# First batch's rotary embedding shared between GPSIMD and the Vector engine, with start-up work on the Vector queue reordered

A Trainium2 kernel in raw Bass, reviewed for correctness before it was run.

## The reference

~~~python
import numpy as np
import jax
import jax.numpy as jnp
def _softmax(x, axis=-1):
    return jax.nn.softmax(x, axis=axis)
def _gelu(x):
    return jax.nn.gelu(x, approximate=True)
def _silu(x):
    return jax.nn.silu(x)
def _sigmoid(x):
    return jax.nn.sigmoid(x)
def _layernorm(x, axis=-1, eps=1e-05):
    m = jnp.mean(x, axis=axis, keepdims=True)
    v = jnp.var(x, axis=axis, keepdims=True)
    return (x - m) / jnp.sqrt(v + eps)
def _scatter_add(tgt, idx, src, axis=0):
    return tgt.at[idx].add(src)
def _segment_sum(src, seg, n):
    return jax.ops.segment_sum(src, seg, n)
kernel_name = 'mk_sandwich_d1_jaxref_r4_190b6e'
def setup_inputs(seed: int=0):
    np.random.seed(seed)
    _w = jnp.asarray
    def _L0_attn_setup():
        import jax, jax.numpy as jnp
        import numpy as np
        H = 16
        def rotate_half(x):
            x1 = x[..., ::2]
            x2 = x[..., 1::2]
            return jnp.concatenate((-x2, x1), axis=-1)
        def rope_cache(n, hd):
            freqs = 10000.0 ** (-jnp.arange(0, hd, 2, dtype=jnp.float32) / hd)
            angles = jnp.arange(n, dtype=jnp.float32)[:, None] * freqs
            sin = jnp.sin(angles)
            cos = jnp.cos(angles)
            sin = jnp.stack([sin, sin], axis=-1).reshape(n, hd)
            cos = jnp.stack([cos, cos], axis=-1).reshape(n, hd)
            return (sin, cos)
        key = jax.random.key(seed)
        k1, k2, k3 = jax.random.split(key, 3)
        dim, inner = (256, 256)
        x = jax.random.normal(k1, (2, 512, dim), dtype=jnp.float32)
        w_qkv = jax.random.normal(k2, (dim, 3 * inner), dtype=jnp.float32) * dim ** (-0.5)
        w_out = jax.random.normal(k3, (inner, dim), dtype=jnp.float32) * inner ** (-0.5)
        b_out = jnp.zeros((dim,), dtype=jnp.float32)
        return {'x': x, 'w_qkv': w_qkv, 'w_out': w_out, 'b_out': b_out}
    _L0_attn_in = _L0_attn_setup()
    def _L0_ffn_setup():
        import jax, jax.numpy as jnp
        import numpy as np
        TOP_K = 2
        key = jax.random.key(seed)
        ks = jax.random.split(key, 7)
        B, L, D, H, E, S = (2, 512, 256, 128, 16, 512)
        s = lambda fan_in: (1.0 / np.sqrt(fan_in)).astype(np.float32)
        return {'x': jax.random.normal(ks[0], (B, L, D), jnp.float32), 'gate_w': jax.random.normal(ks[1], (E, D), jnp.float32) * s(D), 'w1': jax.random.normal(ks[2], (E, H, D), jnp.float32) * s(D), 'w2': jax.random.normal(ks[3], (E, D, H), jnp.float32) * s(H), 'sfc1': jax.random.normal(ks[4], (S, D), jnp.float32) * s(D), 'sfc2': jax.random.normal(ks[5], (S, D), jnp.float32) * s(D), 'sfc3': jax.random.normal(ks[6], (D, S), jnp.float32) * s(S)}
    _L0_ffn_in = _L0_ffn_setup()
    _d = {'L0_attn_x': _L0_attn_in['x'], 'L0_attn_w_qkv': _L0_attn_in['w_qkv'], 'L0_attn_w_out': _L0_attn_in['w_out'], 'L0_attn_b_out': _L0_attn_in['b_out'], 'L0_ffn_gate_w': _L0_ffn_in['gate_w'], 'L0_ffn_w1': _L0_ffn_in['w1'], 'L0_ffn_w2': _L0_ffn_in['w2'], 'L0_ffn_sfc1': _L0_ffn_in['sfc1'], 'L0_ffn_sfc2': _L0_ffn_in['sfc2'], 'L0_ffn_sfc3': _L0_ffn_in['sfc3']}
    _x0 = _d['L0_attn_x']
    _d['L0_attn_x'] = jax.random.normal(jax.random.fold_in(jax.random.key(seed), 1), (8, 512, 256), dtype=_x0.dtype)
    del _x0
    return _d
def reference(L0_attn_x, L0_attn_w_qkv, L0_attn_w_out, L0_attn_b_out, L0_ffn_gate_w, L0_ffn_w1, L0_ffn_w2, L0_ffn_sfc1, L0_ffn_sfc2, L0_ffn_sfc3):
    def _L0_attn_ref(x, w_qkv, w_out, b_out):
        import jax, jax.numpy as jnp
        import numpy as np
        H = 16
        def rotate_half(x):
            x1 = x[..., ::2]
            x2 = x[..., 1::2]
            return jnp.concatenate((-x2, x1), axis=-1)
        def rope_cache(n, hd):
            freqs = 10000.0 ** (-jnp.arange(0, hd, 2, dtype=jnp.float32) / hd)
            angles = jnp.arange(n, dtype=jnp.float32)[:, None] * freqs
            sin = jnp.sin(angles)
            cos = jnp.cos(angles)
            sin = jnp.stack([sin, sin], axis=-1).reshape(n, hd)
            cos = jnp.stack([cos, cos], axis=-1).reshape(n, hd)
            return (sin, cos)
        b, n, dim = x.shape
        qkv = x @ w_qkv
        q, k, v = jnp.split(qkv, 3, axis=-1)
        heads = lambda t: t.reshape(b, n, H, -1).transpose(0, 2, 1, 3)
        q, k, v = (heads(q), heads(k), heads(v))
        hd = q.shape[-1]
        sin, cos = rope_cache(n, hd)
        q = q * cos + rotate_half(q) * sin
        k = k * cos + rotate_half(k) * sin
        scale = hd ** (-0.5)
        dots = jnp.einsum('bhid,bhjd->bhij', q, k) * scale
        attn = jax.nn.softmax(dots, axis=-1)
        out = jnp.einsum('bhij,bhjd->bhid', attn, v)
        out = out.transpose(0, 2, 1, 3).reshape(b, n, H * hd)
        return out @ w_out + b_out
    def _L0_ffn_ref(x, gate_w, w1, w2, sfc1, sfc2, sfc3):
        import jax, jax.numpy as jnp
        import numpy as np
        TOP_K = 2
        B, L, D = x.shape
        E = gate_w.shape[0]
        shared = jnp.einsum('bls,ds->bld', jax.nn.silu(jnp.einsum('bld,sd->bls', x, sfc1)) * jnp.einsum('bld,sd->bls', x, sfc2), sfc3)
        logits = jnp.einsum('bld,ed->ble', x, gate_w)
        top_w, top_idx = jax.lax.top_k(logits, TOP_K)
        top_w = jax.nn.softmax(top_w, axis=-1)
        xf = x.reshape(-1, D)
        T = xf.shape[0]
        idx = top_idx.reshape(T, TOP_K)
        wk = top_w.reshape(T, TOP_K)
        dispatch = jnp.zeros((T, E), xf.dtype).at[jnp.arange(T)[:, None], idx].add(wk)
        h = jax.nn.silu(jnp.einsum('td,ehd->teh', xf, w1))
        moe = jnp.einsum('teh,te,edh->td', h, dispatch, w2)
        return moe.reshape(B, L, D) + shared
    x = L0_attn_x
    x = x + _layernorm(_L0_attn_ref(_layernorm(x, axis=-1), L0_attn_w_qkv, L0_attn_w_out, L0_attn_b_out), axis=-1)
    x = x + _layernorm(_L0_ffn_ref(_layernorm(x, axis=-1), L0_ffn_gate_w, L0_ffn_w1, L0_ffn_w2, L0_ffn_sfc1, L0_ffn_sfc2, L0_ffn_sfc3), axis=-1)
    return x
_drawn_inputs = setup_inputs
def setup_inputs(seed=0):
    import zlib
    import numpy as np
    out = dict(_drawn_inputs(seed))
    spreads = {'L0_attn_b_out': (0.0, 0.1)}
    factors = {}
    for name, (base, spread) in spreads.items():
        noise = np.random.default_rng([zlib.crc32(name.encode()), seed]).standard_normal(out[name].shape)
        drawn = base * np.exp(spread * noise) if base else spread * noise
        out[name] = jnp.asarray(drawn.astype(out[name].dtype))
    for name, factor in factors.items():
        out[name] = (out[name] * factor).astype(out[name].dtype)
    return out
~~~

## The kernel before

This version passed the check below.

Parts that the change does not touch are left out, as marked.

~~~python
import concourse.bass as bass
from concourse import mybir
from contextlib import ExitStack
B, N, D, H, HD = 8, 512, 256, 16, 16
P = 128
QT = N // P
DC = D // P
GH = 4
NG = H // GH
EPS = 1e-5
F32 = mybir.dt.float32
F32R = mybir.dt.float32r
ALU = mybir.AluOpType
ACT = mybir.ActivationFunctionType
AX = mybir.AxisListType
def later(count):
    return not isinstance(count, int) or count > 0
def attention(nc, ctx, x_in, w_qkv, cos_in, sin_in, ident_in, rows_in, X, O, ident, ident_r):
    def sb(name, shape, dt=F32):
        return ctx.enter_context(nc.sbuf_tensor(name, shape, dt))
    def ps(name):
        return ctx.enter_context(nc.psum_tensor(name, [P, 512], F32))
    def sem(name):
        return ctx.enter_context(nc.semaphore(name))
    w_raw = sb("w_raw", [P, DC, 3 * D])
    w_hi = sb("w_hi", [P, DC, 3 * D], F32R)
    w_lo = sb("w_lo", [P, DC, 3 * D], F32R)
    cos = sb("cos", [P, QT, HD])
    sin = sb("sin", [P, QT, HD])
    halves = sb("halves", [P, QT])
    zero = sb("zero", [P, D])
# ... lines 32 to 37 left out
    xt_lo = sb("xt_lo", [P, DC, N], F32R)
    qk_raw = [sb(f"qk_raw{i}", [P, 2 * D]) for i in range(2)]
    rope_a = sb("rope_a", [P, 2 * D])
    rope_b = sb("rope_b", [P, 2 * D])
    qk = [sb(f"qk{i}", [P, QT, 2 * D]) for i in range(2)]
    v_aug = [sb(f"v_aug{i}", [P, QT, H, 2 * HD]) for i in range(2)]
    stage_q = [[sb(f"stage_q{g}{p}", [P, QT, P], F32R) for p in range(2)] for g in range(2)]
    stage_k = [sb(f"stage_k{i}", [P, QT, P], F32R) for i in range(2)]
    q_st = [[sb(f"q_st{g}{p}", [P, N], F32R) for p in range(2)] for g in range(2)]
    k_st = [[[sb(f"k_st{g}{p}{a}", [P, N], F32R) for a in range(2)] for p in range(2)] for g in range(2)]
    probs = [[sb(f"probs{h}{k}", [P, N]) for k in range(QT)] for h in range(2)]
    negmax = [sb(f"negmax{p}", [P, QT, 2]) for p in range(2)]
    o_t = sb("o_t", [P, N])
    rden = sb("rden", [P, QT * GH])
    score = [ps(f"score{i}") for i in range(2)]
    natural = [ps(f"natural{i}") for i in range(2)]
    av = ps("av")
    bank_t = ps("bank_t")
    bank_a = ps("bank_a")
    bank_o = ps("bank_o")
    held = [sem(f"held{i}") for i in range(2)]
    zero_done = sem("zero_done")
    filled = sem("filled")
    x_first = sem("x_first")
    x_rest = sem("x_rest")
    w_loaded = sem("w_loaded")
    tables = sem("tables")
    w_hi_done = sem("w_hi_done")
    w_split = sem("w_split")
    consts = sem("consts")
    ones_v = sem("ones_v")
    stats_done = sem("stats_done")
    aggr_done = sem("aggr_done")
    var_done = sem("var_done")
    rstd_done = sem("rstd_done")
    xn_done = sem("xn_done")
    xt_ps = sem("xt_ps")
    xth_done = sem("xth_done")
    xtl_done = sem("xtl_done")
    qk_ps = sem("qk_ps")
    qk_out = sem("qk_out")
    v_ps = sem("v_ps")
    v_done = sem("v_done")
    rope_part = sem("rope_part")
    qk_done = sem("qk_done")
    stage_hi = sem("stage_hi")
    staged = sem("staged")
    tr_ps = sem("tr_ps")
    q_done = sem("q_done")
    k_done = sem("k_done")
    nat_ps = sem("nat_ps")
    max_done = sem("max_done")
    nm_hi = sem("nm_hi")
    nm_done = sem("nm_done")
    mt_ps = sem("mt_ps")
    mt_done = sem("mt_done")
    sc_ps = sem("sc_ps")
    exp_done = sem("exp_done")
    av_ps = sem("av_ps")
    ot_done = sem("ot_done")
    nt_ps = sem("nt_ps")
    rden_done = sem("rden_done")
    on_done = sem("on_done")
    x_v = x_in.rearrange("b (t p) d -> p (b t) d", p=P)
    w_v = w_qkv.rearrange("(c p) n -> p c n", p=P)
    A_JOBS = [("xt", 0), ("xt", 1), ("qk", 0), ("qk", 1), ("qk", 2), ("v", 0), ("qk", 3), ("v", 1)]
    A_PE = dict(zip([(0, 0), (0, 4), (0, 9), (0, 12), (1, 1), (1, 4), (1, 9), (1, 12)], A_JOBS))
    A_OUT = dict(zip([(0, 1), (0, 7), (0, 10), (0, 15), (1, 2), (1, 7), (1, 10), (1, 15)], A_JOBS))
    A_LOW = {(0, 2): 0, (0, 8): 1}
    T_PE = {1: (1, 1, "q"), 4: (1, 1, "k"), 8: (2, 0, "q"), 11: (2, 0, "k")}
    T_OUT = {3: (1, 1, "q", 0), 5: (1, 1, "k", 0), 6: (1, 1, "k", 1), 9: (2, 0, "q", 0), 13: (2, 0, "k", 0), 14: (2, 0, "k", 1)}
    SPLIT, M_PE, M_OUT = {0: (0, 1), 8: (1, 0)}, {2: (0, 1), 10: (1, 0)}, {4: (0, 1), 11: (1, 0)}
    STAGE = {5: (0, "q"), 7: (0, "k"), 12: (1, "q"), 13: (1, "k")}
    NORM_APPLY = {8: 0, 9: 1, 11: 2, 14: 3}
    O_OUT, N_PE, NORMALISE = 2, 5, 6
    def columns(buf, off, n, dt):
        return (buf[:, :, :] if dt == F32R else buf[:, :, :].bitcast(F32)).rearrange(
            "p t (a r) -> p t a r", a=2)[:, :, :, off:off + n]
    def staging(odd, g, p, kind):
        c0 = (kind == "k") * D + (g * GH + 2 * p) * HD
        src = qk[odd][:, :, c0:c0 + 2 * HD].rearrange("p t (a j) -> p t a j", a=2)
        if kind == "q":
            return stage_q[g % 2][p], (0, 32), 16, src
        return stage_k[p], (0, 16), 32, src
    def pairs(engine, batch):
        for b in range(2):
            batch(b, b % 2, b > 0, True)
        with engine.Fori(1, B // 2 - 1) as two:
            for odd in range(2):
                batch(two * 2 + odd, odd, True, True)
        for b in range(B - 2, B):
            batch(b, b % 2, True, b < B - 1)
    def sync_engine(sp):
        sp.dma_start(X[:, 0:QT, :], x_v[:, 0:QT, :]).then_inc(x_first, 16)
        sp.dma_start(w_raw[:, :, :], w_v).then_inc(w_loaded, 16)
        sp.dma_start(ident[:, :], ident_in).then_inc(tables, 16)
        sp.dma_start(cos[:, :, :], cos_in.rearrange("(t p) d -> p t d", p=P)).then_inc(tables, 16)
        sp.dma_start(sin[:, :, :], sin_in.rearrange("(t p) d -> p t d", p=P)).then_inc(tables, 16)
        for b in range(1, B):
            sp.dma_start(X[:, b * QT:(b + 1) * QT, :], x_v[:, b * QT:(b + 1) * QT, :]).then_inc(x_rest, 16)
        sp.wait_ge(zero_done, 1)
        fill = rows_in.rearrange("(n s p) d -> n p s d", n=4, p=P)
        for n in range(4):
            sp.dma_start(fill[n], zero[:, :].unsqueeze(1).broadcast_to([P, fill.shape[2], D])).then_inc(filled, 16)
        sp.wait_ge(filled, 64)
    def gpsimd_engine(pool):
        nc.gpsimd.memset(halves[:, :], -0.5)
        nc.gpsimd.memset(zero[:, :], 0.0).then_inc(zero_done, 1)
        for p in range(2):
            for g in range(2):
                nc.gpsimd.memset(stage_q[g][p][:, :, :].bitcast(F32), 0.0)
            nc.gpsimd.memset(stage_k[p][:, :, :].bitcast(F32), 0.0)
        for i in range(2):
            last = nc.gpsimd.memset(v_aug[i][:, :, :, :], 1.0)
        last.then_inc(ones_v, 1)
        pool.wait_ge(ones_v, 1)
        for p in range(2):
            ones = stage_k[p][:, :, :].bitcast(F32).rearrange("p t (a r) -> p (t a) r", a=2)
            last = nc.gpsimd.memset(ones[:, :, 48:50], 1.0)
        last.then_inc(consts, 1)
        pool.wait_ge(consts, 2)
        def row_scale(b):
            pool.wait_ge(var_done, b + 1)
            if later(b):
                pool.wait_ge(xn_done, b * QT)
            nc.gpsimd.tensor_tensor(rstd[:, :], vareps[:, :], halves[:, :], ALU.pow).then_inc(rstd_done, 1)
        def rope(b, odd, t):
            n = b * QT + t
            heads = lambda a: a.rearrange("p (h d) -> p h d", d=HD)
            src = heads(qk_raw[t % 2][:, :])
            c = cos[:, t, :].unsqueeze(1).broadcast_to([P, 2 * H, HD])
            s_ = sin[:, t, :]
            pool.wait_ge(qk_out, n + 1)
            if later(n):
                pool.wait_ge(qk_done, n)
            nc.gpsimd.tensor_tensor(heads(rope_a[:, :]), src, c, ALU.mult).then_inc(rope_part, 1)
            nc.gpsimd.tensor_tensor(heads(rope_b[:, :])[:, :, 0:8], src[:, :, 1::2],
                                    s_[:, 0:8].unsqueeze(1).broadcast_to([P, 2 * H, 8]), ALU.mult).then_inc(rope_part, 1)
            nc.gpsimd.tensor_tensor(heads(rope_b[:, :])[:, :, 8:16], src[:, :, 0::2],
                                    s_[:, 8:16].unsqueeze(1).broadcast_to([P, 2 * H, 8]), ALU.mult).then_inc(rope_part, 1)
            pool.wait_ge(rope_part, n * 3 + 3)
            nc.gpsimd.tensor_tensor(qk[odd][:, t, :], rope_a[:, :], rope_b[:, :], ALU.add).then_inc(qk_done, 1)
        pool.wait_ge(tables, 48)
        row_scale(0)
        for t in range(QT):
            rope(0, 0, t)
        row_scale(1)
        def batch(b, odd, has_prev, has_next):
            if has_next:
                for t in range(QT):
                    rope(b + 1, 1 - odd, t)
            if not (isinstance(b, int) and b + 2 >= B):
                row_scale(b + 2)
        pairs(pool, batch)
    def scalar_engine(act):
        def evacuate_t(G, gp, p, kind, half):
            if kind == "q":
                act.wait_ge(tr_ps, G * 4 + 2 * p + 1)
                if later(G * 16 + 8 * p - 24):
                    act.wait_ge(sc_ps, G * 16 + 8 * p - 24)
                nc.scalar.copy(q_st[gp][p][:, :], bank_t[:, :]).then_inc(q_done, 1)
            else:
                act.wait_ge(tr_ps, G * 4 + 2 * p + 2)
                rows = slice(64 * half, 64 * half + 64)
                nc.scalar.copy(k_st[gp][p][half][rows, :], bank_t[rows, :]).then_inc(k_done, 1)
        def a_job(b, odd, what, n):
            if what == "xt":
                act.wait_ge(xt_ps, b * DC + n + 1)
                if later(b) and n == 0:
                    act.wait_ge(v_ps, b * 2)
                nc.scalar.copy(xt_hi[:, n, :], bank_a[:, :]).then_inc(xth_done, 1)
            if what == "qk":
                act.wait_ge(qk_ps, b * QT + n + 1)
                if later(b * QT + n - 1):
                    act.wait_ge(qk_done, b * QT + n - 1)
                nc.scalar.copy(qk_raw[n % 2][:, :], bank_a[:, :]).then_inc(qk_out, 1)
            if what == "v":
                act.wait_ge(v_ps, b * 2 + n + 1)
                if later(b * H - H) and n == 0:
                    act.wait_ge(av_ps, b * H - H)
                nc.scalar.copy(v_aug[odd][:, 2 * n:2 * n + 2, :, 0:HD].rearrange("p t h d -> p (t h) d"),
                               bank_a[:, :].rearrange("p (h d) -> p h d", d=HD)).then_inc(v_done, 1)
        def max_job(G, gp, p):
            act.wait_ge(mt_ps, G * 2 + p + 1)
            nc.scalar.copy(q_st[gp][p][:, :], bank_o[:, :]).then_inc(mt_done, 1)
        def out_job(G):
# ... lines 224 to 226 left out
            nc.scalar.copy(o_t[:, :], av[:, :]).then_inc(ot_done, 1)
        act.wait_ge(tables, 48)
        nc.scalar.copy(ident_r[:, :], ident[:, :]).then_inc(w_hi_done, 1)
        act.wait_ge(w_loaded, 16)
# ... lines 231 to 234 left out
        for p in range(2):
            for kind, half in (("q", 0), ("k", 0), ("k", 1)):
                evacuate_t(0, 0, p, kind, half)
        max_job(0, 0, 0)
        for kind, half in (("q", 0), ("k", 0), ("k", 1)):
            evacuate_t(1, 1, 0, kind, half)
        def batch(b, odd, has_prev, has_next):
            for g in range(NG):
                G = b * NG + g
                for i in range(GH):
                    head = b * H + g * GH + i
                    for kt in range(QT):
                        act.wait_ge(sc_ps, head * QT + kt + 1)
                        if kt == 0 and later(head - 1):
                            act.wait_ge(av_ps, head - 1)
                        nc.scalar.activation(probs[i % 2][kt][:, :], score[kt % 2][:, :], ACT.Exp,
                                             scale=HD ** -0.5).then_inc(exp_done, 1)
                        u = i * QT + kt
                        if u == O_OUT and (has_prev or g > 0):
                            out_job(G - 1)
                        if u in T_OUT:
                            ahead, p, kind, half = T_OUT[u]
                            if has_next or g + ahead < NG:
                                evacuate_t(G + ahead, (g + ahead) % 2, p, kind, half)
                        if u in M_OUT:
                            ahead, p = M_OUT[u]
# ... lines 261 to 266 left out
    def vector_engine(dve):
        def norm_stats(b, t):
            dve.sem_inc(held[0], 1)
            nc.vector.bn_stats(stats[:, t, :], X[:, bass.ds(b * QT + t, 1), :].rearrange("p a d -> p (a d)")).then_inc(stats_done, 1)
        def norm_aggregate(b):
            dve.wait_ge(stats_done, b * QT + QT)
            dve.sem_inc(held[0], 1)
            for t in range(QT):
                nc.vector.bn_aggr(meanvar[:, t, :], stats[:, t, :]).then_inc(aggr_done, 1)
            dve.wait_ge(aggr_done, b * QT + QT)
            nc.vector.tensor_scalar_add(vareps[:, :], meanvar[:, :, 1], EPS).then_inc(var_done, 1)
        def norm_apply(b, t):
# ... lines 279 to 282 left out
            nc.vector.tensor_scalar(xn[:, t, :], X[:, bass.ds(b * QT + t, 1), :].rearrange("p a d -> p (a d)"),
                                    meanvar[:, t, 0:1], rstd[:, t:t + 1],
                                    ALU.subtract, ALU.mult).then_inc(xn_done, 1)
        def xt_low(b, c):
            dve.wait_ge(xth_done, b * DC + c + 1)
# ... lines 288 to 293 left out
                dve.wait_ge(nm_done, G * 2 + i // 2 - 1)
            nc.vector.tensor_reduce(negmax[i // 2][:, t, i % 2:i % 2 + 1], natural[t % 2][:, :], AX.X, ALU.max,
                                    negate=True).then_inc(max_done, 1)
        def max_split(G, gp, p):
            dve.wait_ge(max_done, G * 16 + 8 * p + 8)
            place = lambda off, dt: columns(stage_q[gp][p], off, 1, dt).rearrange("p t a r -> p t (a r)")
            nc.vector.tensor_copy(place(48, F32R), negmax[p][:, :, :]).then_inc(nm_hi, 1)
            dve.wait_ge(nm_hi, G * 2 + p + 1)
            nc.vector.tensor_tensor(place(49, F32R), negmax[p][:, :, :], place(48, F32), ALU.subtract).then_inc(nm_done, 1)
        def stage(b, odd, g, p, kind):
            G = b * NG + g
            buf, his, lo, src = staging(odd, g, p, kind)
            if kind == "q":
                if g == 0 and p == 0:
                    dve.wait_ge(qk_done, b * QT + QT)
                if later((G - 2) * 2 + p + 1):
                    dve.wait_ge(mt_ps, (G - 2) * 2 + p + 1)
                    dve.sem_inc(held[0], 1)
                    nc.vector.memset(columns(buf, 48, 2, F32), 0.0)
            elif later((G - 1) * 4 + 2 * p + 2):
                dve.wait_ge(tr_ps, (G - 1) * 4 + 2 * p + 2)
            nc.vector.tensor_copy(columns(buf, his[0], HD, F32R), src).then_inc(stage_hi, 1)
            nc.vector.tensor_copy(columns(buf, his[1], HD, F32R), src)
            dve.wait_ge(stage_hi, G * 4 + 2 * p + (kind == "k") + 1)
            nc.vector.tensor_tensor(columns(buf, lo, HD, F32R), src, columns(buf, his[0], HD, F32), ALU.subtract).then_inc(staged, 1)
        def normalise(b, g):
            G = b * NG + g
            dve.wait_ge(nt_ps, G + 1)
            view = bank_o[:, :].rearrange("p (t i) -> p t i", i=2 * HD)
            nc.vector.reciprocal(rden[:, :], view[:, :, HD]).then_inc(rden_done, 1)
            dve.wait_ge(rden_done, G + 1)
            nc.vector.tensor_tensor(
                O[:, bass.ds(b * QT, QT), g * GH * HD:(g + 1) * GH * HD].rearrange("p t (i j) -> p t i j", i=GH),
                view[:, :, 0:HD].rearrange("p (t i) j -> p t i j", t=QT),
                rden[:, :].rearrange("p (t i) -> p t i", t=QT).unsqueeze(3).broadcast_to([P, QT, GH, HD]),
                ALU.mult).then_inc(on_done, 1)
        for g in range(2):
            for p in range(2):
                nc.vector.memset(k_st[g][p][0][64:128, :].bitcast(F32), 0.0)
                last = nc.vector.memset(k_st[g][p][1][0:64, :].bitcast(F32), 0.0)
        last.then_inc(consts, 1)
        dve.wait_ge(x_first, 16)
        for t in range(QT):
            norm_stats(0, t)
        norm_aggregate(0)
        dve.wait_ge(w_hi_done, 2)
        nc.vector.tensor_tensor(w_lo[:, :, :], w_raw[:, :, :], w_hi[:, :, :].bitcast(F32),
                                ALU.subtract).then_inc(w_split, 1)
        for t in range(QT):
            norm_apply(0, t)
        for c in range(DC):
            xt_low(0, c)
        dve.wait_ge(consts, 2)
        for g in range(2):
            for p in range(2):
                for kind in "qk":
                    stage(0, 0, g, p, kind)
        for i in range(GH):
            if i == 2:
                max_split(0, 0, 0)
            for t in range(QT):
                row_max(0, i, t)
        dve.wait_ge(x_rest, 16 * (B - 1))
        for t in range(QT):
            norm_stats(1, t)
        norm_aggregate(1)
        for t in range(QT):
            norm_apply(1, t)
        def batch(b, odd, has_prev, has_next):
            for g in range(NG):
                G = b * NG + g
                ahead = has_next or g < NG - 1
                for i in range(GH):
                    for kt in range(QT):
                        u = i * QT + kt
                        if ahead:
                            row_max(G + 1, i, kt)
                        if u in SPLIT and (SPLIT[u][0] == 0 or ahead):
                            max_split(G + SPLIT[u][0], (g + SPLIT[u][0]) % 2, SPLIT[u][1])
                        if (g, u) in A_LOW and has_next:
                            xt_low(b + 1, A_LOW[g, u])
                        if u == NORMALISE and g > 0:
                            normalise(b, g - 1)
                        if u == NORMALISE and g == 0 and has_prev:
                            normalise(b - 1, NG - 1)
                        if u in STAGE:
                            if g < 2:
                                stage(b, odd, g + 2, *STAGE[u])
                            elif has_next:
                                stage(b + 1, 1 - odd, g - 2, *STAGE[u])
                        if g == NG - 1 and not (isinstance(b, int) and b + 2 >= B):
                            if 1 <= u < 1 + QT:
                                norm_stats(b + 2, u - 1)
                            if u == 1 + QT:
                                norm_aggregate(b + 2)
                            if u in NORM_APPLY:
                                norm_apply(b + 2, NORM_APPLY[u])
        pairs(dve, batch)
        normalise(B - 1, NG - 1)
    def tensor_engine(pe):
        def a_job(b, what, n):
            if what == "xt":
# ... lines 396 to 404 left out
                return
            if what == "qk":
                if n == 0:
                    pe.wait_ge(xtl_done, b * DC + DC)
                elif n == QT - 1:
                    pe.wait_ge(v_done, b * 2 + 1)
                else:
                    pe.wait_ge(qk_out, b * QT + n)
                tiles, cols, width = [n], slice(0, 2 * D), 2 * D
            else:
                pe.wait_ge(qk_out, b * QT + 3 + n)
                tiles, cols, width = [2 * n, 2 * n + 1], slice(2 * D, 3 * D), D
            terms = [(k, t, c, x, w) for k, t in enumerate(tiles) for c in range(DC)
                     for x, w in ((xt_lo, w_hi), (xt_hi, w_lo), (xt_hi, w_hi))]
            for j, (k, t, c, x, w) in enumerate(terms):
                last = nc.tensor.matmul(bank_a[:, k * width:(k + 1) * width], x[:, c, t * P:(t + 1) * P], w[:, c, cols],
                                        start=j == 0, stop=j == len(terms) - 1, skip_group_check=True)
            last.then_inc(qk_ps if what == "qk" else v_ps, 1)
        def t_job(G, gp, p, kind):
            if kind == "q":
                pe.wait_ge(staged, G * 4 + 2 * p + 1)
                if later(G * 2 + p):
                    pe.wait_ge(k_done, (G * 2 + p) * 2)
                src = stage_q[gp][p]
            else:
                pe.wait_ge(staged, G * 4 + 2 * p + 2)
                pe.wait_ge(q_done, G * 2 + p + 1)
                src = stage_k[p]
            for t in range(QT):
                last = nc.tensor.matmul(bank_t[:, t * P:(t + 1) * P], src[:, t, :], ident_r[:, :], start=True, stop=True)
            last.then_inc(tr_ps, 1)
        def natural_scores(G, gp, i, t):
# ... lines 437 to 459 left out
        def attend(b, odd, hl, kt):
# ... lines 461 to 465 left out
            if hl == 0 and kt == 0:
                pe.wait_ge(v_done, b * 2 + 2)
            last = nc.tensor.matmul(av[32 * i:32 * i + 32, :], v_aug[odd][:, kt, hl, :], probs[hl % 2][kt][:, :],
                                    start=kt == 0, stop=kt == QT - 1)
            if kt == QT - 1:
# ... lines 471 to 473 left out
        for what, n in A_JOBS:
            if (what, n) == ("qk", 0):
                pe.wait_ge(w_split, 1)
            a_job(0, what, n)
        for p in range(2):
            for kind in "qk":
                t_job(0, 0, p, kind)
        for i in range(GH):
            for t in range(QT):
                natural_scores(0, 0, i, t)
            if i == 2:
                m_job(0, 0, 0)
        for kind in "qk":
            t_job(1, 1, 0, kind)
        def batch(b, odd, has_prev, has_next):
            for g in range(NG):
                G = b * NG + g
# ... lines 491 to 531 left out
NT = B * QT
E, HID = 16, 128
S = 512
SC = S // P
U32 = mybir.dt.uint32
TILES = 2 * NT + E
class Chain:
    def __init__(self, engine, semaphore, per):
        self.engine, self.semaphore, self.per, self.round, self.n = engine, semaphore, per, 0, 0
    def start(self, round_):
        self.round, self.n = round_, 0
    def step(self, instruction):
        self.n += 1
        instruction.then_inc(self.semaphore, 1)
        self.engine.wait_ge(self.semaphore, self.round * self.per + self.n)
def for_rows(engine, row):
    row(0)
    with engine.Fori(1, B) as b:
        row(b)
def run_block(nc, sync=None, gpsimd=None, scalar=None, vector=None, tensor=None):
# ... lines 552 to 564 left out
def feed_forward(nc, ctx, w_out, b_out, gate_t, experts_t, iota_in, upper_in, steps_in, rows128_in, rows_in, rows_out, out, X, O, ident):
    def sb(name, shape, dt=F32):
        return ctx.enter_context(nc.sbuf_tensor(name, shape, dt))
    def sem(name):
        return ctx.enter_context(nc.semaphore(name))
# ... lines 570 to 572 left out
    ALL = S3 + SC * D
    CHUNK = ALL // B
# ... lines 575 to 596 left out
    PORTIONS = [(0, CHUNK // P // 2), (CHUNK // P // 2, CHUNK // P - CHUNK // P // 2)]
# ... lines 598 to 601 left out
    def in_row(b):
        return not isinstance(b, int) or 0 <= b < B
    def row_steps(engine, step):
        for s in range(4):
            step(s)
        with engine.Fori(4, B - 1) as s:
            step(s)
        for s in range(B - 1, B + 3):
            step(s)
    with ExitStack() as sub:
        psem = lambda name: sub.enter_context(nc.semaphore("p_" + name))
        sbt = lambda name, shape, dt=F32: sub.enter_context(nc.sbuf_tensor("p_" + name, shape, dt))
        bank = lambda name, shape: sub.enter_context(nc.psum_tensor("p_" + name, shape, F32))
# ... lines 615 to 627 left out
        first_row = sbt("first_row", [P, P], F32R)
        heads = sbt("heads", [P, QT, D])
        x2 = sbt("x2", [P, QT, D])
        ta_hi, ta_lo, tc_hi, tc_lo = (sbt(x, [P, DC, N], F32R) for x in ("ta_hi", "ta_lo", "tc_hi", "tc_lo"))
# ... lines 632 to 647 left out
        bank_l = bank("l", [P, QT, E])
        small = lambda c0, n: (small_h[:, c0:c0 + n], small_l[:, c0:c0 + n])
        GW, BIAS = DC * D, DC * D + DC * P
        def sync(sp):
            sp.dma_start(small_raw[:, 0:GW], w_out).then_inc(small_in, 16)
            sp.dma_start(small_raw[:, GW:BIAS], gate_t).then_inc(small_in, 16)
            sp.dma_start(small_raw[:, BIAS:], b_out[None, :].broadcast_to([P, D])).then_inc(small_in, 16)
            sp.dma_start(iota[:, :], iota_in).then_inc(small_in, 16)
            sp.dma_start(rows128[:, :], rows128_in).then_inc(small_in, 16)
# ... lines 657 to 687 left out
        def scalar(act):
# ... lines 689 to 691 left out
            def copy_heads(b):
                if later(b):
                    act.wait_ge(ta_s, b * DC)
                nc.scalar.copy(heads[:, :, :], tiles_of(O, b)).then_inc(flat_s, 1)
            def step(s):
                if in_row(s):
# ... lines 698 to 742 left out
        def vector(dve):
            chain = Chain(dve, chain_s, 5)
            def statistics(i, b, source, bn_s, ag_s, var_s):
                for t in range(QT):
                    if i == 0 and t % 2 == 0:
                        dve.wait_ge(proj_s, b * 2 + t // 2 + 1)
                    dve.sem_inc(held[0], 1)
                    nc.vector.bn_stats(stats[i][:, t, :], source(t)).then_inc(bn_s, 1)
                dve.wait_ge(bn_s, b * QT + QT)
                dve.sem_inc(held[0], 1)
                for t in range(QT):
                    last = nc.vector.bn_aggr(meanvar[i][:, t, :], stats[i][:, t, :])
# ... lines 755 to 757 left out
            def scale_of_mean(i):
                return nc.vector.scalar_tensor_tensor(nmr[i][:, :], meanvar[i][:, :, 0], -1.0, rstd[i][:, :], ALU.mult, ALU.mult)
            def step(s):
                if in_row(s):
# ... lines 762 to 779 left out
                if in_row(b):
                    dve.wait_ge(z_s, b * QT + QT)
                    nc.vector.tensor_tensor(tiles_of(X, b), tiles_of(X, b), tiles_of(O, b), ALU.add).then_inc(x1_s, 1)
                b = s - 2
                if in_row(b):
# ... lines 785 to 803 left out
                if in_row(e):
                    dve.wait_ge(ratio_s, e + 1)
                    chain.step(nc.vector.tensor_scalar_add(den[:, :], ratio[:, :], 1.0))
                    chain.step(nc.vector.reciprocal(wts[:, bass.ds(e * QT, QT), 0], den[:, :]))
                    nc.vector.tensor_tensor(wts[:, bass.ds(e * QT, QT), 1], ratio[:, :], wts[:, bass.ds(e * QT, QT), 0], ALU.mult).then_inc(route_s, 1)
            nc.vector.memset(first_row[:, :].bitcast(F32), 0.0).then_inc(small_lo, 1)
            dve.wait_ge(small_lo, 1)
# ... lines 811 to 814 left out
        def tensor(pe):
            def transposes(banks, src, sem):
                for c in range(DC):
                    for t in range(QT):
# ... lines 819 to 866 left out
    HALF = B // 2
    def shared_rows(engine, row):
        row(0, True)
        with engine.Fori(1, HALF - 1) as r:
            row(r, True)
        row(HALF - 1, False)
    def shared_expert(stack, name, b0, moved_s, counted_s):
        (flat_s, tr_s, hi_s, lo_s, a_s, g_s, silu_s, h_s, hh_s, hl_s, y_s, out_s) = (
            stack.enter_context(nc.semaphore(f"{name}_{x}")) for x in "flat tr hi lo a g silu h hh hl y out".split())
        sbt = lambda x, shape, dt=F32: stack.enter_context(nc.sbuf_tensor(f"{name}_{x}", shape, dt))
# ... lines 877 to 881 left out
        bank_t, bank_a, bank_g, bank_y = ([stack.enter_context(nc.psum_tensor(f"{name}_b{x}{c}", [P, N], F32)) for c in range(2)] for x in "tagy")
        class Steps:
# ... lines 884 to 914 left out
            def multiply(dve, r, n):
                m = r * SC + n
                dve.wait_ge(silu_s, m + 1)
                dve.wait_ge(g_s, m + 1)
                nc.vector.tensor_tensor(silu[n % 2][:, :], silu[n % 2][:, :], bank_g[n % 2][:, :], ALU.mult).then_inc(h_s, 1)
            def hidden_low(dve, r, n):
                dve.wait_ge(hh_s, r * SC + n + 1)
# ... lines 922 to 963 left out
    with ExitStack() as sub:
        psem = lambda name: sub.enter_context(nc.semaphore(name))
        sbt = lambda name, shape, dt=F32: sub.enter_context(nc.sbuf_tensor(name, shape, dt))
# ... lines 967 to 1013 left out
        def vector(dve):
# ... lines 1015 to 1017 left out
            for k in range(2):
                chain.step(nc.vector.tensor_tensor(hot[k][:, :, :], experts, ids[:, :, k:k + 1].broadcast_to([P, NT, E]), ALU.is_equal))
            nc.vector.tensor_tensor(both[:, :, :], hot[0][:, :, :], hot[1][:, :, :], ALU.add).then_inc(hot_s, 1)
            dve.wait_ge(pe_s, 1)
            chain.step(nc.vector.tensor_copy(run[0][:, :, :], bank_all))
# ... lines 1023 to 1033 left out
            for shift in (1, 2, 4, 8):
                nc.vector.tensor_copy(end[1 - es][:, 0:shift], end[es][:, 0:shift])
                chain.step(nc.vector.tensor_tensor(end[1 - es][:, shift:E], end[es][:, shift:E], end[es][:, 0:E - shift], ALU.add))
                es = 1 - es
            nc.vector.tensor_tensor(passed[:, :, :], steps[:, :].unsqueeze(2).broadcast_to([1, TILES, E]), end[es][0:1, :].unsqueeze(1).broadcast_to([1, TILES, E]), ALU.is_ge).then_inc(hot_s, 1)
            dve.wait_ge(hot_s, 2)
            chain.step(nc.vector.tensor_reduce(owner[:, :], passed[:, :, :], AX.X, ALU.add))
# ... lines 1041 to 1069 left out
    with ExitStack() as sub:
        psem = lambda name: sub.enter_context(nc.semaphore(name))
        sbt = lambda name, shape, dt=F32: sub.enter_context(nc.sbuf_tensor(name, shape, dt))
# ... lines 1073 to 1084 left out
        bank = lambda name: [sub.enter_context(nc.psum_tensor(f"m_{name}{i}", [P, D], F32)) for i in range(2)]
        bank_x, bank_h, bank_g, bank_y = bank("bx"), bank("bh"), bank("bg"), bank("by")
        def for_tiles(engine, step, lag):
            for s in range(8):
                step(s, s, 0)
# ... lines 1090 to 1108 left out
        def gpsimd(pool):
            def store(four, half):
                pool.wait_ge(yb_s, four * 4 + 4)
                pool.dma_start(out_v[bass.ds(four, 1)].rearrange("a p f d -> p (a f) d"), y[half][:, :, :]).then_inc(store_s[half], 16)
            with pool.Fori(0, TILES // 8) as eight:
                for half in range(2):
                    store(eight * 2 + half, half)
            for half in range(2):
                pool.wait_ge(store_s[half], 16 * (TILES // 8))
        def scalar(act):
            def step(s, i, eight):
# ... lines 1120 to 1142 left out
        def vector(dve):
            def step(s, i, eight):
# ... lines 1145 to 1147 left out
                if valid(s - 1):
                    q = (i - 1) % 2
                    dve.wait_ge(h_s, s)
                    if later(s - 2):
                        dve.wait_ge(silu_s, s - 2)
                    nc.vector.tensor_reduce(pre[q][:, :], bank_h[q][:, :].rearrange("p (k r) -> p r k", k=2), AX.X, ALU.add).then_inc(pre_s, 1)
                if valid(s - 2):
                    dve.wait_ge(ghi_s, s - 1)
# ... lines 1156 to 1198 left out
    with ExitStack() as sub:
        psem = lambda name: sub.enter_context(nc.semaphore("e_" + name))
        sbt = lambda name, shape, dt=F32: sub.enter_context(nc.sbuf_tensor("e_" + name, shape, dt))
# ... lines 1202 to 1264 left out
        def vector(dve):
            def add_expert(j, odd, k, t0):
# ... lines 1267 to 1269 left out
                for t in (t0, t0 + 1):
# ... lines 1271 to 1273 left out
                    nc.vector.scalar_tensor_tensor(one(O, n), picked[odd][t][k][:, :], wts[:, bass.ds(n, 1), k],
                                                   one(O, n), ALU.mult, ALU.add).then_inc((sum0_s, sum_s)[k], 1)
            def variances(b):
                for t in range(QT):
# ... lines 1278 to 1287 left out
            def scale_of_mean(b):
                dve.wait_ge(pow_s, b + 1)
                if later(b):
                    dve.wait_ge(z_s, b * QT)
                nc.vector.scalar_tensor_tensor(nmr[:, :], meanvar[:, :, 0], -1.0, rstd[:, :], ALU.mult, ALU.mult).then_inc(nmr_s, 1)
            def residual(b):
                dve.wait_ge(z_s, b * QT + QT)
                nc.vector.tensor_tensor(tiles_of(X, b), tiles_of(X, b), tiles_of(O, b), ALU.add).then_inc(res_s, 1)
            def pair(j, has_next):
                shared.multiply(dve, j, 0)
# ... lines 1298 to 1339 left out
def transformer_layer(nc, x, w_qkv, w_out, b_out, gate_t, experts_t, cos, sin, ident_in, iota,
                      upper, steps, rows128, rows_in, rows_out, out):
    with ExitStack() as ctx:
        X = ctx.enter_context(nc.sbuf_tensor("X", [P, NT, D], F32))
        O = ctx.enter_context(nc.sbuf_tensor("O", [P, NT, D], F32))
        ident = ctx.enter_context(nc.sbuf_tensor("identity", [P, P], F32))
        ident_r = ctx.enter_context(nc.sbuf_tensor("identity_r", [P, P], F32R))
# ... lines 1347 to 1353 left out
def kernel(L0_attn_x, L0_attn_w_qkv, L0_attn_w_out, L0_attn_b_out, L0_ffn_gate_w, L0_ffn_w1, L0_ffn_w2,
# ... lines 1355 to 1369 left out
    inputs = {
# ... lines 1371 to 1384 left out
        "rows128": np.tile(np.arange(NT, dtype=np.float32) * P, (P, 1)),
        "iota": np.tile(np.arange(E, dtype=np.float32), (P, 1)),
    }
    nc = bacc.Bacc("TRN2", target_bir_lowering=False, num_devices=1)
    aps = {k: nc.dram_tensor("in_" + k, a.shape, mybir.dt.from_np(a.dtype), kind="ExternalInput").ap()
           for k, a in inputs.items()}
    out = nc.dram_tensor("out", (B, N, D), F32, kind="ExternalOutput").ap()
    rows_in, rows_out = (nc.dram_tensor(name, (TILES * P, D), F32, kind="Internal").ap() for name in ("rows_in", "rows_out"))
# ... lines 1393 to 1396 left out
~~~

## The change

The change shortens the prologue of the attention phase. The four rotary tiles of batch 0 used to run one after another on GPSIMD; now GPSIMD takes tiles 0 and 2 while the Vector engine takes tiles 1 and 3, using `probs[1][0]` and `probs[1][1]` as scratch before the softmax needs them. A common helper, `rope_products`, issues the three multiplies on either engine, and `qk_done` is handed back and forth so that its count still rises in tile order. The Vector engine also computes batch 0's layer-norm statistics before it clears the `k_st` buffers.

~~~diff
--- before.py
+++ after.py
@@ -78,8 +78,9 @@
     qk_out = sem("qk_out")
     v_ps = sem("v_ps")
     v_done = sem("v_done")
     rope_part = sem("rope_part")
+    rope_sum = sem("rope_sum")
     qk_done = sem("qk_done")
     stage_hi = sem("stage_hi")
     staged = sem("staged")
     tr_ps = sem("tr_ps")
@@ -118,8 +119,17 @@
         src = qk[odd][:, :, c0:c0 + 2 * HD].rearrange("p t (a j) -> p t a j", a=2)
         if kind == "q":
             return stage_q[g % 2][p], (0, 32), 16, src
         return stage_k[p], (0, 16), 32, src
+    def rope_products(engine, t, a, b):
+        heads = lambda x: x.rearrange("p (h d) -> p h d", d=HD)
+        src = heads(qk_raw[t % 2][:, :])
+        c = cos[:, t, :].unsqueeze(1).broadcast_to([P, 2 * H, HD])
+        engine.tensor_tensor(heads(a[:, :]), src, c, ALU.mult).then_inc(rope_part, 1)
+        for half in range(2):
+            cols = slice(8 * half, 8 * half + 8)
+            engine.tensor_tensor(heads(b[:, :])[:, :, cols], src[:, :, 1 - half::2],
+                                 sin[:, t, cols].unsqueeze(1).broadcast_to([P, 2 * H, 8]), ALU.mult).then_inc(rope_part, 1)
     def pairs(engine, batch):
         for b in range(2):
             batch(b, b % 2, b > 0, True)
         with engine.Fori(1, B // 2 - 1) as two:
@@ -162,25 +172,17 @@
                 pool.wait_ge(xn_done, b * QT)
             nc.gpsimd.tensor_tensor(rstd[:, :], vareps[:, :], halves[:, :], ALU.pow).then_inc(rstd_done, 1)
         def rope(b, odd, t):
             n = b * QT + t
-            heads = lambda a: a.rearrange("p (h d) -> p h d", d=HD)
-            src = heads(qk_raw[t % 2][:, :])
-            c = cos[:, t, :].unsqueeze(1).broadcast_to([P, 2 * H, HD])
-            s_ = sin[:, t, :]
             pool.wait_ge(qk_out, n + 1)
             if later(n):
                 pool.wait_ge(qk_done, n)
-            nc.gpsimd.tensor_tensor(heads(rope_a[:, :]), src, c, ALU.mult).then_inc(rope_part, 1)
-            nc.gpsimd.tensor_tensor(heads(rope_b[:, :])[:, :, 0:8], src[:, :, 1::2],
-                                    s_[:, 0:8].unsqueeze(1).broadcast_to([P, 2 * H, 8]), ALU.mult).then_inc(rope_part, 1)
-            nc.gpsimd.tensor_tensor(heads(rope_b[:, :])[:, :, 8:16], src[:, :, 0::2],
-                                    s_[:, 8:16].unsqueeze(1).broadcast_to([P, 2 * H, 8]), ALU.mult).then_inc(rope_part, 1)
+            rope_products(nc.gpsimd, t, rope_a, rope_b)
             pool.wait_ge(rope_part, n * 3 + 3)
             nc.gpsimd.tensor_tensor(qk[odd][:, t, :], rope_a[:, :], rope_b[:, :], ALU.add).then_inc(qk_done, 1)
         pool.wait_ge(tables, 48)
         row_scale(0)
-        for t in range(QT):
+        for t in (0, 2):
             rope(0, 0, t)
         row_scale(1)
         def batch(b, odd, has_prev, has_next):
             if has_next:
@@ -326,25 +328,34 @@
                 O[:, bass.ds(b * QT, QT), g * GH * HD:(g + 1) * GH * HD].rearrange("p t (i j) -> p t i j", i=GH),
                 view[:, :, 0:HD].rearrange("p (t i) j -> p t i j", t=QT),
                 rden[:, :].rearrange("p (t i) -> p t i", t=QT).unsqueeze(3).broadcast_to([P, QT, GH, HD]),
                 ALU.mult).then_inc(on_done, 1)
+        dve.wait_ge(x_first, 16)
+        for t in range(QT):
+            norm_stats(0, t)
+        norm_aggregate(0)
         for g in range(2):
             for p in range(2):
                 nc.vector.memset(k_st[g][p][0][64:128, :].bitcast(F32), 0.0)
                 last = nc.vector.memset(k_st[g][p][1][0:64, :].bitcast(F32), 0.0)
         last.then_inc(consts, 1)
-        dve.wait_ge(x_first, 16)
-        for t in range(QT):
-            norm_stats(0, t)
-        norm_aggregate(0)
         dve.wait_ge(w_hi_done, 2)
         nc.vector.tensor_tensor(w_lo[:, :, :], w_raw[:, :, :], w_hi[:, :, :].bitcast(F32),
                                 ALU.subtract).then_inc(w_split, 1)
         for t in range(QT):
             norm_apply(0, t)
         for c in range(DC):
             xt_low(0, c)
         dve.wait_ge(consts, 2)
+        dve.wait_ge(tables, 48)
+        for t in (1, 3):
+            dve.wait_ge(qk_out, t + 1)
+            rope_products(nc.vector, t, probs[1][0], probs[1][1])
+            dve.wait_ge(rope_part, t * 3 + 3)
+            nc.vector.tensor_tensor(qk[0][:, t, :], probs[1][0][:, :], probs[1][1][:, :], ALU.add).then_inc(rope_sum, 1)
+            dve.wait_ge(rope_sum, t // 2 + 1)
+            dve.wait_ge(qk_done, t)
+            dve.sem_inc(qk_done, 1)
         for g in range(2):
             for p in range(2):
                 for kind in "qk":
                     stage(0, 0, g, p, kind)
~~~

## The check

The check is the build for the chip, then a run in the instruction-level simulator with its race detector on. The run must end, and the outputs must be finite and agree with the reference within bounds. The ways it can end:

A. it passes
B. a data race: two accesses to the same memory (SBUF, PSUM or DRAM) that nothing orders, a PSUM bank conflict among them
C. a semaphore race: a wait that different increments can meet, or an increment or clear that is not ordered with a wait and can change what the wait sees
D. deadlock or hang: instructions wait on each other for ever, whether the build finds the cycle, the simulator stops, or the run times out
E. NaN or inf turns up in an output or on the way
F. wrong values: finite, but they differ from the reference by more than the check allows
G. a read of memory that was never written or still holds another tile's data, or an access out of bounds
H. the build refuses the kernel: no space, an operand or instruction that the hardware rules do not allow, or a check of the builder such as low-precision accumulation
I. the chip stops the program with an error

## The review, before the run

**Least trusted: `rope_part`.** It used to have one incrementing engine, GPSIMD, with each tile held until the previous one was done by `pool.wait_ge(qk_done, n)`. Now `rope_products` increments it from both engines.

Trace batch 0.
- Pool, tile 0: waits `qk_out >= 1`, issues three multiplies (+3), then `pool.wait_ge(rope_part, n * 3 + 3)`, which is `>= 3`.
- DVE, tile 1: waits `consts`, `tables` and `qk_out >= 2`, then issues three multiplies (+3) on the same semaphore.

Does `qk_out >= 2` imply that Pool's tile 0 is past its wait? ACT's copy of tile 1 waits `qk_ps >= 2` and, under `if later(b * QT + n - 1)`, on `qk_done`. For n=1 that argument is 0, so there is no wait. PE's job for tile 1 waits only on `qk_out >= 1`. `consts` and `tables` precede Pool's tile 0. Nothing on this path comes from Pool's products.

DVE's increments for tile 1 are therefore unordered with Pool's `>= 3`. One Pool product and two DVE products would satisfy it, and the add could read `rope_a` or `rope_b` half written. The Trainium skill, in "GPSIMD Engine Reference", says that Pool program order is no barrier between the Q7 cores, so this wait cannot be counted as redundant.

The pattern repeats at tile 2. Pool waits `rope_part >= 9`. DVE's tile 3 starts on `qk_out >= 4`, whose ACT copy waits only `qk_done >= 2`. That count is reached before Pool's tile 2 begins, so three DVE increments can stand in for Pool's.

In likely timing Pool finishes tile 0 near or before DVE's first product, because PE's six matmuls and an ACT copy lie between. Values may well come out right, but no wait enforces it. A detector that follows ordering should object to the semaphore.

**DVE's own waits on `rope_part`.** `>= 6` is exact: Pool's tile 2 needs `qk_done >= 2`, which DVE gives afterwards. `>= 12` is exact too, since Pool's batch 1 needs `qk_done >= 4`. The batch 0 total is 12, so batch 1 starting at `>= 15` is consistent.

**`qk_done`.** Pool makes 1; DVE waits `>= 1` and makes 2; Pool waits `>= 2` and makes 3; DVE waits `>= 3` and makes 4. The handoff is strictly ordered. `dve.sem_inc(qk_done, 1)` follows the `rope_sum` wait, so the add has completed.

**`rope_sum`.** The waits are 1 and 2 for t = 1 and 3, and DVE is the only incrementer. They also protect the scratch between the two tiles.

**`qk_raw`.** ACT's tile 2 waits `qk_done >= 1`, its tile 3 waits `>= 2`, and batch 1's first waits `>= 3`. Each covers the last reader of that buffer.

**Scratch in `probs[1]`.** The first Exp into it follows `staged`, `tr_ps`, `q_done` and `sc_ps`, all after DVE's `rope_sum` wait. Shapes are [P, 512] against 2*D = 512.

**`qk[0]`.** Tiles are disjoint between engines, and `stage` waits `qk_done >= 4`.

**Deadlock.** DVE tile 3 needs `qk_out` 4, which needs `qk_done` 2, which DVE already gave. Pool's `consts >= 2` now waits for `norm_aggregate(0)`, which needs only `x_first`. There is no cycle.

**Moved memsets.** They are still ahead of `consts`, and `k_st` is first filled later through `staged` and `tr_ps`.

**Indices and numerics.** `1 - half::2` gives 1::2 then 0::2, matching the old code. The sin columns match, and both engines multiply in fp32.

**Build.** There is one more semaphore and no new SBUF. The operand shapes are ones Pool already used.

Chances: A 7%, B 8%, C 78%, D 2%, E 1%, F 2%, G 0%, H 2%, I 0%.

Forecast: C

## The result

The version failed with a semaphore race.

~~~text
SemaphoreRace: DVE (I-2527) increments semaphore 124:rope_part from 3 to 4 and is not ordered after Pool (I-94)'s wait for it >= 3, which can be met by Pool (I-90) (incremented it to 1), Pool (I-91) (incremented it to 2), Pool (I-92) (incremented it to 3) and also by Pool (I-90) (incremented it to 1), Pool (I-91) (incremented it to 2) and this update: on hardware the wait may pass after either.
~~~

## The repair

A later version passed the same check. Against the failing version:

~~~diff
--- before.py
+++ after.py
@@ -73,18 +73,19 @@
     xn_done = sem("xn_done")
     xt_ps = sem("xt_ps")
     xth_done = sem("xth_done")
     xtl_done = sem("xtl_done")
     qk_ps = sem("qk_ps")
     qk_out = sem("qk_out")
     v_ps = sem("v_ps")
     v_done = sem("v_done")
     rope_part = sem("rope_part")
+    rope_part_v = sem("rope_part_v")
     rope_sum = sem("rope_sum")
     qk_done = sem("qk_done")
     stage_hi = sem("stage_hi")
     staged = sem("staged")
     tr_ps = sem("tr_ps")
     q_done = sem("q_done")
     k_done = sem("k_done")
     nat_ps = sem("nat_ps")
     max_done = sem("max_done")
@@ -114,27 +115,27 @@
     def columns(buf, off, n, dt):
         return (buf[:, :, :] if dt == F32R else buf[:, :, :].bitcast(F32)).rearrange(
             "p t (a r) -> p t a r", a=2)[:, :, :, off:off + n]
     def staging(odd, g, p, kind):
         c0 = (kind == "k") * D + (g * GH + 2 * p) * HD
         src = qk[odd][:, :, c0:c0 + 2 * HD].rearrange("p t (a j) -> p t a j", a=2)
         if kind == "q":
             return stage_q[g % 2][p], (0, 32), 16, src
         return stage_k[p], (0, 16), 32, src
-    def rope_products(engine, t, a, b):
+    def rope_products(engine, t, a, b, done):
         heads = lambda x: x.rearrange("p (h d) -> p h d", d=HD)
         src = heads(qk_raw[t % 2][:, :])
         c = cos[:, t, :].unsqueeze(1).broadcast_to([P, 2 * H, HD])
-        engine.tensor_tensor(heads(a[:, :]), src, c, ALU.mult).then_inc(rope_part, 1)
+        engine.tensor_tensor(heads(a[:, :]), src, c, ALU.mult).then_inc(done, 1)
         for half in range(2):
             cols = slice(8 * half, 8 * half + 8)
             engine.tensor_tensor(heads(b[:, :])[:, :, cols], src[:, :, 1 - half::2],
-                                 sin[:, t, cols].unsqueeze(1).broadcast_to([P, 2 * H, 8]), ALU.mult).then_inc(rope_part, 1)
+                                 sin[:, t, cols].unsqueeze(1).broadcast_to([P, 2 * H, 8]), ALU.mult).then_inc(done, 1)
     def pairs(engine, batch):
         for b in range(2):
             batch(b, b % 2, b > 0, True)
         with engine.Fori(1, B // 2 - 1) as two:
             for odd in range(2):
                 batch(two * 2 + odd, odd, True, True)
         for b in range(B - 2, B):
             batch(b, b % 2, True, b < B - 1)
     def sync_engine(sp):
@@ -165,30 +166,30 @@
             ones = stage_k[p][:, :, :].bitcast(F32).rearrange("p t (a r) -> p (t a) r", a=2)
             last = nc.gpsimd.memset(ones[:, :, 48:50], 1.0)
         last.then_inc(consts, 1)
         pool.wait_ge(consts, 2)
         def row_scale(b):
             pool.wait_ge(var_done, b + 1)
             if later(b):
                 pool.wait_ge(xn_done, b * QT)
             nc.gpsimd.tensor_tensor(rstd[:, :], vareps[:, :], halves[:, :], ALU.pow).then_inc(rstd_done, 1)
-        def rope(b, odd, t):
+        def rope(b, odd, t, elsewhere=2):
             n = b * QT + t
             pool.wait_ge(qk_out, n + 1)
             if later(n):
                 pool.wait_ge(qk_done, n)
-            rope_products(nc.gpsimd, t, rope_a, rope_b)
-            pool.wait_ge(rope_part, n * 3 + 3)
+            rope_products(nc.gpsimd, t, rope_a, rope_b, rope_part)
+            pool.wait_ge(rope_part, (n - elsewhere) * 3 + 3)
             nc.gpsimd.tensor_tensor(qk[odd][:, t, :], rope_a[:, :], rope_b[:, :], ALU.add).then_inc(qk_done, 1)
         pool.wait_ge(tables, 48)
         row_scale(0)
         for t in (0, 2):
-            rope(0, 0, t)
+            rope(0, 0, t, t // 2)
         row_scale(1)
         def batch(b, odd, has_prev, has_next):
             if has_next:
                 for t in range(QT):
                     rope(b + 1, 1 - odd, t)
             if not (isinstance(b, int) and b + 2 >= B):
                 row_scale(b + 2)
         pairs(pool, batch)
     def scalar_engine(act):
@@ -343,20 +344,20 @@
                                 ALU.subtract).then_inc(w_split, 1)
         for t in range(QT):
             norm_apply(0, t)
         for c in range(DC):
             xt_low(0, c)
         dve.wait_ge(consts, 2)
         dve.wait_ge(tables, 48)
         for t in (1, 3):
             dve.wait_ge(qk_out, t + 1)
-            rope_products(nc.vector, t, probs[1][0], probs[1][1])
-            dve.wait_ge(rope_part, t * 3 + 3)
+            rope_products(nc.vector, t, probs[1][0], probs[1][1], rope_part_v)
+            dve.wait_ge(rope_part_v, (t // 2 + 1) * 3)
             nc.vector.tensor_tensor(qk[0][:, t, :], probs[1][0][:, :], probs[1][1][:, :], ALU.add).then_inc(rope_sum, 1)
             dve.wait_ge(rope_sum, t // 2 + 1)
             dve.wait_ge(qk_done, t)
             dve.sem_inc(qk_done, 1)
         for g in range(2):
             for p in range(2):
                 for kind in "qk":
                     stage(0, 0, g, p, kind)
         for i in range(GH):
~~~

## Which parts matter

Each of these was run through the same check:

- only the part of the repair at lines 82 to 82 (from `rope_sum = sem("rope_sum")`) of the failing version: failed with a semaphore race, as before
- only the part of the repair at lines 174 to 174 (from `def rope(b, odd, t):`) of the failing version: failed with a semaphore race, as before
- the repair without its part at lines 127 to 131 (from `engine.tensor_tensor(heads(a[:, :]), src, c, ALU.mult).then_inc(rope_p`) of the failing version: failed with a semaphore race, as before

## Why

The fault is one semaphore, `rope_part`, incremented by two engines while Pool takes a count on it as proof that its own products are done.

The helper ends each of its three multiplies with `.then_inc(rope_part, 1)`. Pool calls it as `rope_products(nc.gpsimd, t, rope_a, rope_b)` and DVE as `rope_products(nc.vector, t, probs[1][0], probs[1][1])`. In the version before, only Pool incremented `rope_part`.

**Counting out the message.** Pool's tile 0 has n = 0. It makes three increments (1, 2, 3) and then waits at `pool.wait_ge(rope_part, n * 3 + 3)`, which is `>= 3`. No other wait has that value, so I-94 is this wait and I-90, I-91 and I-92 are tile 0's products. Pool's tile 2 cannot start before `qk_done >= 2`, which follows DVE's tile 1. The update from 3 to 4 is therefore the first DVE product, for t = 1.

Before that product DVE waits for `consts`, `tables` and `qk_out >= 2`. The first two precede Pool's tile 0. For `qk_out`, ACT's copy of tile 1 has `later(b * QT + n - 1)` with argument 0, so it does not wait on `qk_done`. PE's job for tile 1 waits only on `qk_out >= 1`. Nothing there comes after Pool's wait, so two Pool increments and one DVE increment can also make 3.

In the simulated run all three Pool increments came first, as "from 3 to 4" shows. The tool objects to the missing order, not to a value it saw go wrong.

By the code, the same hole is open at tile 2. Pool waits `rope_part >= 9`, while DVE's tile 3 needs `qk_out >= 4`, whose ACT copy waits on `qk_done` only for `>= 2`. The message covers only the first place.

**The repair.** `rope_products` takes a `done` argument. Pool passes `rope_part` and DVE passes the new `rope_part_v`, so each semaphore has one incrementer.

The waits then count one engine's products:
- Pool's `(n - elsewhere) * 3 + 3` gives 3 at tile 0, 6 at tile 2 (`elsewhere` is 1) and 9 at n = 4 (`elsewhere` is 2).
- DVE's `(t // 2 + 1) * 3` gives 3 and 6.

This is a cure. No DVE increment can meet a Pool wait on `rope_part` any more, at either place.

**The runs of parts.** Declaring `rope_part_v` alone failed as before, and so did the new signature of `rope` alone; neither moves an increment. The repair without the two `then_inc(done, 1)` lines also failed with a semaphore race, so the rest of the repair is no cure without redirecting the increments.

The recounted waits go with it. If Pool kept `n * 3 + 3`, tile 2 would wait for 9 on a semaphore that then reaches 6, so by the arithmetic it would hang (not run).

The earlier statistics, the later `k_st` memsets, `rope_sum` and the `qk_done` handoff are unchanged in the repaired version, which passed, so they are not the fault.

**Not settled.** The tool text of the three partial runs is not printed. No run isolates the hole at tile 2.

## On a chip

The tool says that "on hardware the wait may pass after either", and by the code Pool's add could then be issued while one of its own products is in flight. Whether it would read wrong bytes is not shown: the stale read that the Trainium skill, "GPSIMD Engine Reference", reports is of partitions another Q7 core wrote, while here each partition's products and add belong to the same core. In the simulated run Pool's three increments came first.

## The review in hindsight

The forecast was right and named the very wait and increment in the message. The deciding step was to ask "Does `qk_out >= 2` imply that Pool's tile 0 is past its wait?" and then to evaluate ACT's guard: "For n=1 that argument is 0, so there is no wait." That ruled out ACT's `qk_done` guard as something that orders DVE's tile 1 after Pool's `>= 3`; PE's job and DVE's earlier waits gave no such order either.

It also guessed the timing correctly. Pool's increments did come first in the run, and it said that the detector, not the values, would object.

One argument is weaker than it was put. The review rested the need for the wait on Pool program order being "no barrier between the Q7 cores". The skill page's hazard is a read of partitions that a different core wrote. `rope_a`, `rope_b` and the output slice all span the same 128 partitions, so core k reads back only what core k wrote, and that page does not show the wait to be necessary. The verdict did not depend on it, because the semaphore rule is broken either way.

## What to carry to other kernels

When work that one engine did is split over two through a shared helper, look at every semaphore the helper increments. A wait for a count means "my own instructions are done" only if the count cannot be reached without all of them, whatever increments other engines can make before that wait has passed. Follow the second engine's waits back to see whether any of them comes after the first engine's wait, with the guards evaluated for the first trips. If none does, and the count can be reached without all of the first engine's own instructions, one cure is to give each engine its own semaphore and recount every wait on both, in later batches too.
